# Last FFN phase: the final group's 2:4 selection in two column halves, per-tile down projection, normalisation, residual add and store, and the order of deferred steps against weight splits

A Trainium2 kernel in raw Bass, reviewed for correctness before it was run.

## The reference

~~~python
import numpy as np
import jax
import jax.numpy as jnp
def _softmax(x, axis=-1):
    return jax.nn.softmax(x, axis=axis)
def _gelu(x):
    return jax.nn.gelu(x, approximate=True)
def _silu(x):
    return jax.nn.silu(x)
def _sigmoid(x):
    return jax.nn.sigmoid(x)
def _layernorm(x, axis=-1, eps=1e-05):
    m = jnp.mean(x, axis=axis, keepdims=True)
    v = jnp.var(x, axis=axis, keepdims=True)
    return (x - m) / jnp.sqrt(v + eps)
def _scatter_add(tgt, idx, src, axis=0):
    return tgt.at[idx].add(src)
def _segment_sum(src, seg, n):
    return jax.ops.segment_sum(src, seg, n)
kernel_name = 'mk_sandwich_d2_jaxref_r4_a6207f'
def setup_inputs(seed: int=0):
    np.random.seed(seed)
    _w = jnp.asarray
    def _L0_attn_setup():
        import jax, jax.numpy as jnp
        import numpy as np
        import math
        EMBED_DIM = 512
        NUM_HEADS = 32
        GROUPS = 4
        HEAD_DIM = EMBED_DIM // NUM_HEADS
        HPG = NUM_HEADS // GROUPS
        key = jax.random.key(seed)
        k_x, k_wq, k_bq, k_wkv, k_bkv = jax.random.split(key, 5)
        B, L = (4, 1024)
        scale = 1.0 / math.sqrt(EMBED_DIM)
        return {'x': jax.random.normal(k_x, (B, L, EMBED_DIM), dtype=jnp.float32), 'Wq': jax.random.normal(k_wq, (EMBED_DIM, EMBED_DIM), dtype=jnp.float32) * scale, 'bq': jax.random.normal(k_bq, (EMBED_DIM,), dtype=jnp.float32) * 0.01, 'Wkv': jax.random.normal(k_wkv, (EMBED_DIM, 2 * HEAD_DIM * GROUPS), dtype=jnp.float32) * scale, 'bkv': jax.random.normal(k_bkv, (2 * HEAD_DIM * GROUPS,), dtype=jnp.float32) * 0.01}
    _L0_attn_in = _L0_attn_setup()
    def _L0_ffn_setup():
        import jax, jax.numpy as jnp
        import numpy as np
        EPS = 1e-08
        def _quantize(w):
            gamma = jnp.mean(jnp.abs(w))
            return jnp.clip(jnp.round(w / (gamma + EPS)), -1.0, 1.0)
        def _bitlinear(x, w):
            return jnp.matmul(x, _quantize(w).T)
        key = jax.random.key(seed)
        k1, k2, k3, k4 = jax.random.split(key, 4)
        d, h = (512, 1408)
        x = jax.random.normal(k1, (4, 512, d), dtype=jnp.float32)
        w1 = jax.random.normal(k2, (h, d), dtype=jnp.float32)
        w2 = jax.random.normal(k3, (h, d), dtype=jnp.float32)
        w3 = jax.random.normal(k4, (d, h), dtype=jnp.float32)
        return {'x': x, 'w1': w1, 'w2': w2, 'w3': w3}
    _L0_ffn_in = _L0_ffn_setup()
    def _L1_attn_setup():
        import jax, jax.numpy as jnp
        import numpy as np
        import math
        D_MODEL = 512
        N_HEADS = 16
        N_KV_HEADS = 4
        MAX_SEQ_LEN = 512
        ROPE_THETA = 10000.0
        DK = D_MODEL // N_HEADS
        B, T = (2, 512)
        def rope_tables(T, dk, theta, dtype=jnp.float32):
            pairs = jnp.arange(dk // 2, dtype=dtype)
            freqs = 1.0 / theta ** (2.0 * pairs / dk)
            pos = jnp.arange(T, dtype=dtype)
            angles = pos[:, None] * freqs[None, :]
            return (jnp.cos(angles), jnp.sin(angles))
        def apply_rope(t, cos, sin):
            te = t[..., 0::2]
            to = t[..., 1::2]
            oe = te * cos - to * sin
            oo = te * sin + to * cos
            return jnp.stack([oe, oo], axis=-1).reshape(t.shape)
        key = jax.random.key(seed)
        k1, k2, k3, k4 = jax.random.split(key, 4)
        s = 1.0 / math.sqrt(D_MODEL)
        x = jax.random.normal(k1, (B, T, D_MODEL), dtype=jnp.float32)
        q_w = jax.random.normal(k2, (D_MODEL, D_MODEL), dtype=jnp.float32) * s
        kv_w = jax.random.normal(k3, (2 * N_KV_HEADS * DK, D_MODEL), dtype=jnp.float32) * s
        c_w = jax.random.normal(k4, (D_MODEL, D_MODEL), dtype=jnp.float32) * s
        return {'x': x, 'q_w': q_w, 'kv_w': kv_w, 'c_w': c_w}
    _L1_attn_in = _L1_attn_setup()
    def _L1_ffn_setup():
        import jax, jax.numpy as jnp
        import numpy as np
        def _sparsify_2to4(h):
            B, S, I = h.shape
            g = h.reshape(B, S, I // 4, 4)
            a = jnp.abs(g)
            _, idx = jax.lax.top_k(a, 2)
            pos = jnp.arange(4)
            mask = (pos == idx[..., 0:1]) | (pos == idx[..., 1:2])
            return (g * mask.astype(g.dtype)).reshape(B, S, I)
        key = jax.random.key(seed)
        k1, k2, k3, k4 = jax.random.split(key, 4)
        B, S, H, I = (4, 512, 512, 2048)
        x = jax.random.normal(k1, (B, S, H), dtype=jnp.float32)
        w_gate = jax.random.normal(k2, (H, I), dtype=jnp.float32) / np.sqrt(H)
        w_up = jax.random.normal(k3, (H, I), dtype=jnp.float32) / np.sqrt(H)
        w_down = jax.random.normal(k4, (I, H), dtype=jnp.float32) / np.sqrt(I)
        return {'x': x, 'w_gate': w_gate, 'w_up': w_up, 'w_down': w_down}
    _L1_ffn_in = _L1_ffn_setup()
    _d = {'L0_attn_x': _L0_attn_in['x'], 'L0_attn_Wq': _L0_attn_in['Wq'], 'L0_attn_bq': _L0_attn_in['bq'], 'L0_attn_Wkv': _L0_attn_in['Wkv'], 'L0_attn_bkv': _L0_attn_in['bkv'], 'L0_ffn_w1': _L0_ffn_in['w1'], 'L0_ffn_w2': _L0_ffn_in['w2'], 'L0_ffn_w3': _L0_ffn_in['w3'], 'L1_attn_q_w': _L1_attn_in['q_w'], 'L1_attn_kv_w': _L1_attn_in['kv_w'], 'L1_attn_c_w': _L1_attn_in['c_w'], 'L1_ffn_w_gate': _L1_ffn_in['w_gate'], 'L1_ffn_w_up': _L1_ffn_in['w_up'], 'L1_ffn_w_down': _L1_ffn_in['w_down']}
    _x0 = _d['L0_attn_x']
    _d['L0_attn_x'] = jax.random.normal(jax.random.fold_in(jax.random.key(seed), 1), (2, 1024, 512), dtype=_x0.dtype)
    del _x0
    return _d
def reference(L0_attn_x, L0_attn_Wq, L0_attn_bq, L0_attn_Wkv, L0_attn_bkv, L0_ffn_w1, L0_ffn_w2, L0_ffn_w3, L1_attn_q_w, L1_attn_kv_w, L1_attn_c_w, L1_ffn_w_gate, L1_ffn_w_up, L1_ffn_w_down):
    def _L0_attn_ref(x, Wq, bq, Wkv, bkv):
        import jax, jax.numpy as jnp
        import numpy as np
        import math
        EMBED_DIM = 512
        NUM_HEADS = 32
        GROUPS = 4
        HEAD_DIM = EMBED_DIM // NUM_HEADS
        HPG = NUM_HEADS // GROUPS
        B, L, _ = x.shape
        q = (x @ Wq + bq).reshape(B, L, GROUPS, HPG, HEAD_DIM)
        kv = (x @ Wkv + bkv).reshape(B, L, GROUPS, 2, HEAD_DIM)
        k, v = (kv[:, :, :, 0], kv[:, :, :, 1])
        scores = jnp.einsum('blghd,blgd->blgh', q, k)[..., None] / math.sqrt(HEAD_DIM)
        attn = jax.nn.softmax(scores, axis=-1)
        out = attn * v[:, :, :, None, :]
        return out.reshape(B, L, EMBED_DIM)
    def _L0_ffn_ref(x, w1, w2, w3):
        import jax, jax.numpy as jnp
        import numpy as np
        EPS = 1e-08
        def _quantize(w):
            gamma = jnp.mean(jnp.abs(w))
            return jnp.clip(jnp.round(w / (gamma + EPS)), -1.0, 1.0)
        def _bitlinear(x, w):
            return jnp.matmul(x, _quantize(w).T)
        x1 = _bitlinear(x, w1)
        x2 = _bitlinear(x, w2)
        hidden = jax.nn.sigmoid(x1) * x2
        return _bitlinear(hidden, w3)
    def _L1_attn_ref(x, q_w, kv_w, c_w):
        import jax, jax.numpy as jnp
        import numpy as np
        import math
        D_MODEL = 512
        N_HEADS = 16
        N_KV_HEADS = 4
        MAX_SEQ_LEN = 512
        ROPE_THETA = 10000.0
        DK = D_MODEL // N_HEADS
        B, T = (2, 512)
        def rope_tables(T, dk, theta, dtype=jnp.float32):
            pairs = jnp.arange(dk // 2, dtype=dtype)
            freqs = 1.0 / theta ** (2.0 * pairs / dk)
            pos = jnp.arange(T, dtype=dtype)
            angles = pos[:, None] * freqs[None, :]
            return (jnp.cos(angles), jnp.sin(angles))
        def apply_rope(t, cos, sin):
            te = t[..., 0::2]
            to = t[..., 1::2]
            oe = te * cos - to * sin
            oo = te * sin + to * cos
            return jnp.stack([oe, oo], axis=-1).reshape(t.shape)
        Bx, Tx, _ = x.shape
        H, HKV, dk = (N_HEADS, N_KV_HEADS, DK)
        rep = H // HKV
        q = x @ q_w.T
        kv = x @ kv_w.T
        k, v = jnp.split(kv, 2, axis=-1)
        q = q.reshape(Bx, Tx, H, dk).transpose(0, 2, 1, 3)
        k = k.reshape(Bx, Tx, HKV, dk).transpose(0, 2, 1, 3)
        v = v.reshape(Bx, Tx, HKV, dk).transpose(0, 2, 1, 3)
        cos, sin = rope_tables(Tx, dk, ROPE_THETA, x.dtype)
        q = apply_rope(q, cos, sin)
        k = apply_rope(k, cos, sin)
        k_ctx = jnp.repeat(k, rep, axis=1)
        v_ctx = jnp.repeat(v, rep, axis=1)
        logits = jnp.einsum('bhqd,bhkd->bhqk', q, k_ctx) / math.sqrt(dk)
        row = jnp.arange(Tx)
        mask = jnp.where(row[None, :] > row[:, None], -jnp.inf, 0.0).astype(x.dtype)
        logits = logits + mask[None, None]
        probs = jax.nn.softmax(logits, axis=-1)
        out = jnp.einsum('bhqk,bhkd->bhqd', probs, v_ctx)
        out = out.transpose(0, 2, 1, 3).reshape(Bx, Tx, D_MODEL)
        return out @ c_w.T
    def _L1_ffn_ref(x, w_gate, w_up, w_down):
        import jax, jax.numpy as jnp
        import numpy as np
        def _sparsify_2to4(h):
            B, S, I = h.shape
            g = h.reshape(B, S, I // 4, 4)
            a = jnp.abs(g)
            _, idx = jax.lax.top_k(a, 2)
            pos = jnp.arange(4)
            mask = (pos == idx[..., 0:1]) | (pos == idx[..., 1:2])
            return (g * mask.astype(g.dtype)).reshape(B, S, I)
        h = jax.nn.silu(jnp.einsum('bsh,hi->bsi', x, w_gate)) * jnp.einsum('bsh,hi->bsi', x, w_up)
        h_sparse = _sparsify_2to4(h)
        return jnp.einsum('bsi,ih->bsh', h_sparse, w_down)
    x = L0_attn_x
    x = x + _layernorm(_L0_attn_ref(_layernorm(x, axis=-1), L0_attn_Wq, L0_attn_bq, L0_attn_Wkv, L0_attn_bkv), axis=-1)
    x = x + _layernorm(_L0_ffn_ref(_layernorm(x, axis=-1), L0_ffn_w1, L0_ffn_w2, L0_ffn_w3), axis=-1)
    x = x + _layernorm(_L1_attn_ref(_layernorm(x, axis=-1), L1_attn_q_w, L1_attn_kv_w, L1_attn_c_w), axis=-1)
    x = x + _layernorm(_L1_ffn_ref(_layernorm(x, axis=-1), L1_ffn_w_gate, L1_ffn_w_up, L1_ffn_w_down), axis=-1)
    return x
_drawn_inputs = setup_inputs
def setup_inputs(seed=0):
    import zlib
    import numpy as np
    out = dict(_drawn_inputs(seed))
    spreads = {}
    factors = {}
    for name, (base, spread) in spreads.items():
        noise = np.random.default_rng([zlib.crc32(name.encode()), seed]).standard_normal(out[name].shape)
        drawn = base * np.exp(spread * noise) if base else spread * noise
        out[name] = jnp.asarray(drawn.astype(out[name].dtype))
    for name, factor in factors.items():
        out[name] = (out[name] * factor).astype(out[name].dtype)
    return out
~~~

## The kernel before

This version passed the check below.

Parts that the change does not touch are left out, as marked.

~~~python
import numpy as np
import concourse.bass as bass
from concourse import mybir
from contextlib import ExitStack
F32 = mybir.dt.float32
F32R = mybir.dt.float32r
BF16 = mybir.dt.bfloat16
F16 = mybir.dt.float16
ALU = mybir.AluOpType
ACT = mybir.ActivationFunctionType
AX = mybir.AxisListType
class Queues:
    def __init__(self, sems):
        self.sems = sems
        self.work = {"pe": [], "act": [], "dve": [], "pool": [], "sp": []}
        self.count = {}
    def put(self, q, fn, waits=(), inc=True):
        done = None
        if inc:
            self.count[q] = self.count.get(q, 0) + 1
            done = (q, self.count[q])
        self.work[q].append((fn, [w for w in waits if w], (q, 1) if inc else None))
        return done
    def dma(self, q, out, in_, sem, waits=()):
        self.count[sem] = self.count.get(sem, 0) + 16
        self.work[q].append((lambda e: e.dma_start(out, in_), [w for w in waits if w], (sem, 16)))
        return (sem, self.count[sem])
    def replay(self, q, eng):
        seen = {}
        for fn, waits, inc in self.work[q]:
            for s, v in waits:
                if seen.get(s, 0) < v:
# ... lines 33 to 39 left out
class Ring:
# ... lines 41 to 44 left out
    def take(self):
        i = self.n % len(self.slots)
        self.n += 1
        waits, self.free[i] = self.free[i], None
        assert waits is not None, "a slot is taken again before its last reader is queued"
        return i, self.slots[i], waits
class Later:
    def __init__(self):
        self.now, self.due = 0, {}
    def __call__(self, steps, fn):
        self.due.setdefault(self.now + steps, []).append(fn)
    def tick(self):
        while self.due.get(self.now):
            self.due[self.now].pop(0)()
    def step(self):
        self.now += 1
def network(nc, x_d, Wq_d, bq_d, Wkv_d, bkv_d, w1_d, w2_d, w3_d, qw_d, kvw_d, cw_d, wg_d, wu_d, wd_d,
            cos_d, sin_d, out_d):
    T, D, NT = 2048, 512, 16
    L = 1024
    EPS = 1e-5
    XS = 2048.0
    HS = 64.0
    ISQ = float(1.0 / np.sqrt(32.0))
    SHIFT = float(14.0 * np.log(2.0) * np.sqrt(32.0))
    BIG = -1.0e30
    NH = 11
    HI_LAG, LO_LAG, PV_LAG, LEAD = 1, 2, 3, 24
    BASE = 16512
    xin = x_d.rearrange("b (t p) d -> p (b t) d", p=128)
    xout = out_d.rearrange("b (t p) d -> p (b t) d", p=128)
    xs_h = nc.dram_tensor("xs", (128, NT, D), F32, kind="Internal").ap()
    ys_h = nc.dram_tensor("ys", (128, NT, D), F32, kind="Internal").ap()
    ks_h = [nc.dram_tensor("ks%d" % b, (2, 64, 2, L), F32, kind="Internal").ap() for b in range(2)]
    qs_h = [[nc.dram_tensor("qs%d%d" % (b, f), (2, 128, 2, L), F32, kind="Internal").ap() for f in range(2)]
            for b in range(2)]
    ctx = ExitStack()
    with ctx:
# ... lines 83 to 86 left out
        sems = {n: ctx.enter_context(nc.semaphore("s_" + n)) for n in names}
        Q = Queues(sems)
        def at(name, shape, dt, kb):
            return nc.alloc_sbuf_tensor_at(name, shape, dt, offset=BASE + int(round(kb * 1024)))
        PS = ctx.enter_context(nc.psum_tensor("PS", [128, 8, 512], F32))
# ... lines 92 to 94 left out
        def tr(out, in_, ident, waits=(), inc=False):
            return Q.put("pe", lambda e: e.transpose(out, in_, ident), waits, inc)
        def act(out, in_, func, waits=(), scale=1.0, bias=0.0, acc=None):
            return Q.put("act", lambda e: e.activation(out, in_, func, scale=scale, bias=bias, accum_out=acc), waits)
        def tt(q, out, a, b, op, waits=()):
# ... lines 100 to 102 left out
        def ts1(q, out, a, s1, op0, waits=()):
            return Q.put(q, lambda e: e.tensor_scalar(out, a, s1, None, op0), waits)
        def stt(q, out, a, s, b, op0, op1, waits=()):
            return Q.put(q, lambda e: e.scalar_tensor_tensor(out=out, in0=a, scalar=s, in1=b, op0=op0, op1=op1), waits)
        def cp(q, out, a, waits=()):
            return Q.put(q, lambda e: e.tensor_copy(out, a), waits)
        def ms(q, out, v, waits=()):
            return Q.put(q, lambda e: e.memset(out, v), waits)
        def red(out, a, op, waits=(), absolute=None):
            return Q.put("dve", lambda e: e.tensor_reduce(out, a, AX.X, op, apply_absolute_value=absolute), waits)
        idf = at("idf", [128, 128], F32, 0)
# ... lines 114 to 118 left out
        SM = at("SM", [128, 1344], F32, 2.25)
# ... lines 120 to 129 left out
        t = ms("pool", mL[:, :], 0.0)
        def sel(out, op, fill, pat, cm, w):
            return Q.put("pool", lambda e: e.affine_select(out=out, in_=out, compare_op=op, fill=fill, base=0,
                                                           pattern=pat, channel_multiplier=cm), w)
# ... lines 134 to 139 left out
        t_ones = ms("dve", mhalf, -0.5)
        def stats(srcs, waits, eps):
            n = len(srcs)
            u = stn[0] % 4
# ... lines 144 to 146 left out
            for i in range(n):
                a = Q.put("dve", lambda e, i=i: e.bn_stats(st[:, 6 * i:6 * i + 6], srcs[i]), waits[i])
                b = Q.put("dve", lambda e, i=i: e.bn_aggr(mv[:, 2 * i:2 * i + 2], st[:, 6 * i:6 * i + 6]), [a])
            m3 = mv.rearrange("p (n two) -> p n two", two=2)
# ... lines 151 to 154 left out
            return [(rs[:, i:i + 1], nb[:, i:i + 1], d) for i in range(n)], b
        def norm(dst, src, rn, waits):
            return act(dst, src, ACT.Identity, [rn[2]] + list(waits), scale=rn[0], bias=rn[1])
        def transpose4(src, waits, bank):
# ... lines 159 to 174 left out
        QW = at("QW", [128, 2, 4, 2, 256], F32R, 8)
        KW = at("KW", [128, 2, 4, 2, 128], F32R, 24)
        VW = at("VW", [128, 2, 4, 128], F32R, 32)
        CWT = at("CWT", [128, 4, 512], F32, 36)
        COS = at("COS", [128, L], F32, 44)
        SIN = at("SIN", [128, L], F32, 48)
# ... lines 181 to 183 left out
        WQ = at("WQ", [128, 2, 4, 512], F32R, 118)
        WKV = at("WKV", [128, 2, 4, 128], F32R, 134)
# ... lines 186 to 192 left out
        BR = at("BR", [1, 640], F32, 168)
        BRH = at("BRH", [1, 2, 640], F32R, 170.5)
        raw = [at("raw0", [128, 5632], F32, 175.75), at("raw1", [128, 5632], F32, 8), at("raw2", [128, 5632], F32, 30)]
        WR = raw[2][:, 0:2560]
# ... lines 197 to 220 left out
        WT = {}
# ... lines 222 to 302 left out
        S = [dict() for _ in range(NT)]
# ... lines 304 to 373 left out
        def a11(i):
            t_x1[i] = tt("pool", xt(i), xt(i), yn1[:, i % 2, :], ALU.add, [S[i]["y"]])
            fr["yn1"][i % 2] = [t_x1[i]]
        def pipeline(stages, n, extra=None):
            for step in range(n + len(stages) - 1):
                for k in reversed(range(len(stages))):
# ... lines 380 to 395 left out
        SPLIT = 21
# ... lines 397 to 498 left out
        def ld(slot, dst, src, extra=()):
            t_rr[slot] = Q.dma("sp", dst, src, "d_rr%d" % slot, list(rr_done[slot]) + list(extra))
        def w_split(bank, f, parts, bi):
            for v, hi, lo in parts:
                th = act(hi, v, ACT.Copy, [f])
# ... lines 504 to 587 left out
        QG = at("QG", [98, 2, 4, L], F32R, 118)
        KG = at("KG", [98, 4, L], F32R, 150)
        VG = at("VG", [128, 8, 4, 98], BF16, 166)
        EX = at("EX", [128, 8, 512], F32, 52)
        PH = at("PH", [128, 8, 2, 512], F16, 68)
        OO = at("OO", [128, 8, 512], F32, 182.25)
# ... lines 594 to 596 left out
        MT = at("MT", [8, 2, 2, 128], F32R, 84)
        CW = qn[:, :, :, :].rearrange("p h a (b n) -> p h (a b) n", b=2)
# ... lines 599 to 603 left out
        OT = at("OT", [128, 2, 2, 4, 128], F32R, 174.25)
# ... lines 605 to 620 left out
        HI_DVE = ((1,), (1, 3, 6, 8))
        LO_DVE = ((0, 7), (0, 2, 5, 7, 10))
        def norm3(b, src, waits, banks, free, ringT=ringT):
            ring, R = Ring(banks), [dict() for _ in range(8)]
            ring.free = free
            def c2(i):
                ti, slot, tw = ringT.take()
                rs, nb, t = rn3[b][i]
                if b == 0 and i % 2:
                    t = ts("dve", slot, src[:, i, :], rs, nb, ALU.mult, ALU.add, [t] + tw)
                else:
                    t = norm(slot, src[:, i, :], rn3[b][i], tw)
                R[i]["t"] = ti, slot, t
            def c3(i):
# ... lines 635 to 646 left out
        ws_d = at("ws_d", [128, 7, 2, 512], F32R, 8)
        xb = [at("xb0", [128, 4, 512], F32, 36), at("xb1", [128, 4, 512], F32, 190.25)]
        sl4 = at("sl4", [128, 4, 512], F32, 44)
        xT4 = [at("xT4a", [128, 2, 4, 512], F32R, 52), at("xT4b", [128, 2, 4, 512], F32R, 86)]
        hm4 = at("hm4", [128, 2, 4, 512], F32, 68)
        ab4 = at("ab4", [128, 4, 512], F32, 182.25)
        HH4 = at("HH4", [128, 2, 4, 512], F32R, 102)
        ws_g = at("ws_g", [128, 4, 2, 512], F32R, 118)
        ws_u = at("ws_u", [128, 4, 2, 512], F32R, 134)
        rw4 = at("rw4", [128, 4, 2048], F32, 150)
        cm4 = at("cm4", [128, 7, 512], BF16, 198.25)
        wg_v = wg_d.rearrange("(c p) (G i) -> G p c i", p=128, G=4)
        wu_v = wu_d.rearrange("(c p) (G i) -> G p c i", p=128, G=4)
# ... lines 660 to 663 left out
        ringF = Ring([4, 5, 6, 7])
        ringT4 = Ring([0, 1, 2, 3])
        xb_free, xT4_free, hm_free = [[], []], [[], []], [[], []]
        y4_free = [[] for _ in range(4)]
        t_xb, t_xT4, t_out = {}, {}, []
        W4 = {}
        hold = {"ab": [], "cm": [], "HH": []}
        RAW = {}
        def w_ask(kind, n):
            if n >= 16:
                return
            G = n % 4
            ri, rs, rw = ringR.take()
            if kind == "d":
                src, dst = wd_v[G], rw4[:, rs, :]
            else:
                src = (wg_v if kind == "g" else wu_v)[G]
                dst = rw4[:, rs, :].rearrange("p (c i) -> p c i", c=4)
            RAW[(kind, n)] = (ri, rs, Q.dma("sp", dst, src, "d_rr%d" % rs, rw))
        def w_split4(kind, s_):
            n, r = s_ // 4, s_ % 4
# ... lines 685 to 689 left out
            if kind == "d":
                src = src[:, r * 512:(r + 1) * 512]
            else:
                src = src.rearrange("p (c g r) -> p r c g", c=4, r=4)[:, r]
                hi, lo = hi.rearrange("p (c g) -> p c g", c=4), lo.rearrange("p (c g) -> p c g", c=4)
            th = act(hi, src, ACT.Copy, [t] + ww)
            tl = tt("pool", lo, src, hi, ALU.subtract, [th, t] + ww)
            if r == 3:
                ringR.free[ri] = [tl]
            W4[(kind, s_)] = (ws, wi, [th, tl])
        def weights(s_):
# ... lines 701 to 708 left out
            if s_ < 63:
                w_split4("d", s_)
        def d_load(k):
            t_xb[k] = Q.dma("sp", xb[k % 2][:, :, :], ys_h[:, 4 * k:4 * k + 4, :], "d_xb%d" % (k % 2),
                            xb_free[k % 2] + [t_ys[2 * (k // 2) + 1]])
        def d_pre(k, rn=None):
            go, R = later, {}
            known, rn = rn is not None, rn or {}
            def p_stats(i):
                (rn[i],), _ = stats([xb[k % 2][:, i, :]], [[t_xb[k]]], EPS)
            def p_norm(i):
                xi, xslot, xw = ringT4.take()
                R[i] = xi, xslot, norm(sl4[:, xslot, :], xb[k % 2][:, i, :], rn[i], xw)
            def p_turn(i):
                xi, xslot, t = R[i]
                bi, bank, fw = ringF.take()
                tp = transpose4(sl4[:, xslot, :], [t] + fw, bank)
                tl = split4(bank, tp, xT4[k % 2][:, 0, :, i * 128:(i + 1) * 128],
                            xT4[k % 2][:, 1, :, i * 128:(i + 1) * 128], xT4_free[k % 2], 1.0)
                ringF.free[bi] = [tl]
                ringT4.free[xi] = [tp]
                t_xT4[k] = tl
            if not known:
                for i in range(4):
                    go(0, lambda i=i: p_stats(i))
            for i in range(4):
                go(1 + i // 2, lambda i=i: p_norm(i))
                if i % 2:
                    go(2 + i // 2, lambda i=i: (p_turn(i - 1), p_turn(i)))
        def d_up(k, G, r):
            xh, xl = xT4[k % 2][:, 0], xT4[k % 2][:, 1]
            par = (4 * k + G) % 2
            bb = []
            for kind in ("g", "u"):
                ws, wi, tw = W4[(kind, 16 * k + 4 * G + r)]
                bi, bank, fw = ringF.take()
                for c in range(4):
                    o = c * 128
                    t = lin3(PS[:, bank, :], (ws[:, 0, o:o + 128], ws[:, 1, o:o + 128]),
                             (xh[:, c, :], xl[:, c, :]), c == 0, c == 3, tw + [t_xT4[k]] + fw, inc=(c == 3))
                rings[kind].free[wi] = [t]
                bb.append((bi, bank, t))
            (gi, gb, tg), (ui, ub, tu) = bb
            si, ss, sw = ringT4.take()
            ta = act(sl4[:, ss, :], PS[:, gb, :], ACT.Silu, [tg] + sw)
            ringF.free[gi] = [ta]
            th = tt("dve", hm4[:, par, r, :], PS[:, ub, :], sl4[:, ss, :], ALU.mult,
                    [tu, ta] + hm_free[par])
            ringF.free[ui] = [th]
            ringT4.free[si] = [th]
            tb = act(ab4[:, r, :], hm4[:, par, r, :], ACT.Abs, [th] + hold["ab"])
            if r == 3 and G == 3:
                xT4_free[k % 2] = [tu]
            return tb
        def d_sparse(k, G, tb):
            a, par, st = ab4, (4 * k + G) % 2, {}
            c01, c02, c03, c12, c13, c23, s0 = (cm4[:, n, :] for n in range(7))
            h = hm4[:, par]
            def compare():
                tt("dve", cm4[:, 0:3, :], a[:, 0:1, :].broadcast_to([128, 3, 512]), a[:, 1:4, :], ALU.is_ge,
                   [tb] + hold["cm"])
                tt("dve", cm4[:, 3:5, :], a[:, 1:2, :].broadcast_to([128, 2, 512]), a[:, 2:4, :], ALU.is_ge)
                st["t"] = tt("dve", c23, a[:, 2, :], a[:, 3, :], ALU.is_ge)
                hold["ab"] = [st["t"]]
            def count():
                t = tt("dve", s0, c01, c02, ALU.add, [st["t"]])
                t = tt("dve", s0, s0, c03, ALU.add, [t])
                t = tt("dve", c03, c03, c13, ALU.add, [t])
                t3 = tt("dve", c03, c03, c23, ALU.add, [t])
                t = tt("dve", c13, c12, c13, ALU.add, [t3])
                t1 = tt("dve", c13, c13, c01, ALU.subtract, [t])
                t = tt("dve", c23, c23, c02, ALU.subtract, [t1])
                t2 = tt("dve", c23, c23, c12, ALU.subtract, [t])
                for n, (c, op, v) in enumerate(((s0, ALU.is_ge, 2.0), (c13, ALU.is_ge, 1.0), (c23, ALU.is_ge, 0.0),
                                                (c03, ALU.is_le, 1.0))):
                    st["t"] = stt("dve", h[:, n, :], c, v, h[:, n, :], op, ALU.mult, [t2])
                hold["cm"] = [st["t"]]
            def split():
                t1 = cp("dve", HH4[:, 0], h, [st["t"]] + hold["HH"])
                st["t2"] = tt("dve", HH4[:, 1], h, HH4[:, 0], ALU.subtract, [t1])
                hm_free[par] = [st["t2"]]
                ready[(k, G)] = st["t2"]
            later(0, compare)
            later(1, count)
            later(2, split)
        ready = {}
        def d_down(k, G):
            for r in range(4):
                ws, wi, tw = W4[("d", 16 * k + 4 * G + r)]
                for i in range(4):
                    sl = slice(i * 128, (i + 1) * 128)
                    t = lin3(PS[:, i, :], (HH4[:, 0, r, sl], HH4[:, 1, r, sl]), (ws[:, 0, :], ws[:, 1, :]),
                             G == 0 and r == 0, G == 3 and r == 3,
                             tw + [ready[(k, G)]] + (y4_free[i] if G == 0 and r == 0 else []),
                             inc=(r == 3 or i == 3))
                    if r == 3:
                        y4_done[i] = t
                rings["d"].free[wi] = [t]
            hold["HH"] = [t]
        y4_done = [None] * 4
        def d_post(k):
            rn = []
            for i in range(4):
                (r,), _ = stats([PS[:, i, :]], [[y4_done[i]]], EPS)
                rn.append(r)
            for i in range(4):
                yi, ys, yw = ringT4.take()
                t = norm(sl4[:, ys, :], PS[:, i, :], rn[i], yw)
                y4_free[i] = [t]
                t = tt("pool", xb[k % 2][:, i, :], xb[k % 2][:, i, :], sl4[:, ys, :], ALU.add, [t])
                ringT4.free[yi] = [t]
            def store():
                t_out.append(Q.dma("sp", xout[:, 4 * k:4 * k + 4, :], xb[k % 2][:, :, :], "d_out%d" % (k % 2), [t]))
                xb_free[k % 2] = [t_out[-1]]
            if k == 3:
                store()
            else:
                later(1, store)
                if k + 2 < 4:
                    later(5, lambda: d_load(k + 2))
        rn4 = {}
        def start4(att):
            for rg in list(rings.values()) + [ringR, ringT4]:
                rg.free = [list(att) for _ in rg.slots]
            xT4_free[0] = list(att)
            w_ask("g", 0)
            w_ask("u", 0)
            w_ask("d", 0)
            d_pre(0, rn4)
        def before4(step):
            later.tick()
            later.step()
            if 2 <= step < 7:
                w_split4(*(("g", 0), ("u", 0), ("g", 1), ("u", 1), ("g", 2))[step - 2])
        t_xT = [None] * 8
        pipeline(norm3(0, xc, end2, [4, 5, 6, 7], [ringB.free[i] for i in range(4)]), 8,
                 lambda step: b_post(3) if step == 7 else None)
        for i in range(4):
            bank_free[i] = y_free[i]
        post2 = counts()
        t_one = ms("pool", KG[96:98, :, :].bitcast(F32), 1.0, post2)
        t_vone = ms("pool", VG[:, :, :, 96:98], 1.0, [t_one])
        KGfree, VGfree = [t_one], [t_vone]
        qn_free = [t_xs[1]]
        for b in range(2):
            ring8 = Ring([4, 5, 6, 7, 0, 1, 2, 3])
            ring8.free = [bank_free[i] for i in ring8.slots]
            def rope(dst, W, sel_, waits, dfree, ring8, out):
                for tb in range(2):
                    sl = slice(tb * 512, (tb + 1) * 512)
                    pp, tm, bis = [], [], []
                    for par in range(2):
                        bi, bank, fw = ring8.take()
                        for c in range(4):
                            t = lin3(PS[:, bank, :], (W[:, 0, c, par, sel_], W[:, 1, c, par, sel_]),
                                     (xT3[:, 0, c, sl], xT3[:, 1, c, sl]), c == 0, c == 3,
                                     [t_xT[4 * tb + 3]] + list(waits) + fw, inc=(c == 3))
                        pp.append(PS[:, bank, :])
                        tm.append(t)
                        bis.append(bi)
                    cs, sn = COS[:, sl], SIN[:, sl]
                    for par in range(2):
                        ai, a_, aw = ringT.take()
                        ci, c_, cw = ringT.take()
                        A, B = a_, c_
                        t1 = tt("dve", A, pp[0], cs if par == 0 else sn, ALU.mult, [tm[0], t_cs[0]] + aw)
                        t2 = tt("dve", B, pp[1], sn if par == 0 else cs, ALU.mult, [tm[1]] + cw)
                        t3 = tt("dve", A, A, B, ALU.subtract if par == 0 else ALU.add, [t2])
                        th = act(dst[:, 0, par, sl], A, ACT.Copy, [t3] + dfree)
                        tl = tt("pool", dst[:, 1, par, sl], A, dst[:, 0, par, sl], ALU.subtract, [th, t3] + dfree)
                        ringT.free[ai] = [tl]
                        ringT.free[ci] = [t3]
                    ring8.free[bis[0]] = [t2]
                    ring8.free[bis[1]] = [t2]
                    out(tb, [tl, th])
            moved = {}
            def k_out(tb, ready):
                sl = slice(tb * 512, (tb + 1) * 512)
                for hl in range(2):
                    moved["k"] = Q.dma("sp", ks_h[b][hl, :, :, sl], qn[0:64, hl, :, sl].bitcast(F32), "d_wk", ready)
            rope(qn, KW, slice(0, 128), [t_cw["k"]], qn_free, ring8, k_out)
            tw_ = moved["k"]
            qn_free = [tw_]
            for piece, hl in enumerate((0, 0, 1)):
                t_K = Q.dma("sp", KG[32 * piece:32 * piece + 32, :, :].bitcast(F32),
                            ks_h[b][hl].rearrange("(g p) a n -> (p a) g n", g=4), "d_kn", [tw_] + KGfree)
            t_QG = {}
            def q_out(f, src):
                def out(tb, ready):
                    sl = slice(tb * 512, (tb + 1) * 512)
                    for hl in range(2):
                        moved[f] = Q.dma("sp", qs_h[b][f][hl, :, :, sl], src[:, hl, :, sl].bitcast(F32),
                                         "d_wq%d" % f, ready)
                return out
            def q_in(g, tw_, pieces=(0, 1, 2)):
                s = g % 2
                for piece in pieces:
                    hl = (0, 1, 0)[piece]
                    t_QG[g] = Q.dma("sp", QG[32 * piece:32 * piece + 32, s, :, :].bitcast(F32),
                                    qs_h[b][g // 2][hl, 64 * s:64 * s + 64].rearrange("(h p) a n -> (p a) h n", h=4),
                                    "d_q%d" % s, [tw_] + QGfree[s])
            rope(qm, QW, slice(0, 128), [t_cw["q"]], qm_free, ring8, q_out(0, qm))
            tq0 = moved[0]
            q_in(0, tq0)
            q_in(1, tq0)
            OO_free = [tq0]
            V_ = {i: {} for i in range(8)}
            def v1(i):
                bi, bank, fw = ring8.take()
                for c in range(4):
                    sl = slice(i * 128, (i + 1) * 128)
                    t = lin3(PS[:, bank, 0:128], (xT3[:, 0, c, sl], xT3[:, 1, c, sl]), (VW[:, 0, c], VW[:, 1, c]),
                             c == 0, c == 3, fw + [t_cw["v"], t_xT[i]], inc=(c == 3))
                V_[i]["b"] = bi, bank, t
            def v2(i):
                bi, bank, t = V_[i]["b"]
                p = PS[:, bank, 0:128].rearrange("p (g d) -> p g d", g=4)
                ti, slot, tw = ringT.take()
                r = slot[:, 0:128].rearrange("p (g d) -> p g d", g=4)
                a1_, a2_, a3_ = (VG[:, i, :, 32 * n:32 * n + 32] for n in range(3))
                t1 = act(a1_, p, ACT.Copy, [t] + VGfree)
                t2 = tt("dve", r, p, a1_, ALU.subtract, [t1] + tw)
                ring8.free[bi] = [t2]
                t3 = cp("dve", a2_, r, [t2])
                V_["t"] = tt("dve", a3_, r, a2_, ALU.subtract, [t3])
                ringT.free[ti] = [V_["t"]]
            pipeline([v1, v2], 8)
# ... lines 936 to 939 left out
            ringS.free = [bank_free[i] for i in range(4)]
            t_m, t_O, h_done = {}, [None, None], {}
            m_free = [[], [], [], []]
            def smax(h, u):
                g, hs = h // 4, h % 4
                i, k0 = units[u]
                W = (i + 1) * 128
# ... lines 947 to 954 left out
                def top():
                    t2 = red(mx[:, h % 4, i, k0 // 512:k0 // 512 + 1], PS[:, bank, 0:k1 - k0], ALU.max,
                             [t] + m_free[h % 4])
                    ringS.free[ri] = [t2]
                    if u == len(units) - 1:
                        m_rows(h, t2)
                later(1, top)
            def m_rows(h, t):
                m, n_ = mx[:, h % 4], negm[:, h % 4, :]
                g, hs, v = h // 4, h % 4, h % 2
                t = tt("dve", m[:, 4:8, 0], m[:, 4:8, 0], m[:, 4:8, 1], ALU.max, [t])
                t = ts("dve", n_, m[:, :, 0], -1.0, SHIFT, ALU.mult, ALU.add, [t])
                m_free[h % 4] = [t]
                def turn():
                    ri, bank, fw = ringS.take()
                    pt = PS[0:8, bank, 0:128]
                    t2 = tr(pt, n_, idf[:, :], [t] + fw, inc=True)
                    m_free[h % 4] = [t2]
                    def rows():
# ... lines 974 to 983 left out
            def st_chunk(h, ci):
                j, q0, q1 = chunks[ci]
                g, hs = h // 4, h % 4
                W = q1 - q0
# ... lines 988 to 1009 left out
                later(HI_LAG, high)
            def pv_chunk(h, j, q0, q1, v, hi_, ready):
                g = h // 4
                for qi in range(q0 // 128, q1 // 128):
# ... lines 1014 to 1016 left out
                    for hl in range(2):
                        t = mm(acc, PH[:, v, hl, off:off + 128], VG[:, j, g, 0:97],
                               j == 0 and qi % 4 == 0 and hl == 0, j == qi and hl == 1,
                               ready + [t_V] + (pv_free[bank] if j == 0 else []),
                               inc=(qi == q1 // 128 - 1 and hl == 1), free=True)
                ringH.free[hi_] = [t]
                for bank, jl in ((6, 3), (7, 7)):
                    if j == jl and (q1 // 128 - 1) // 4 == bank - 6:
                        def take(bank=bank, t=t):
                            P4 = PS[:, bank, :].rearrange("p (t n) -> p t n", t=4)
                            rd = rden[:, h % 2, bank - 6, :]
                            a = Q.put("dve", lambda e: e.reciprocal(rd, P4[:, :, 96]), [t])
                            o = OO[:, 4 * (bank - 6):4 * (bank - 6) + 4, h * 32:(h + 1) * 32]
                            c = red(o, P4[:, :, 0:96].rearrange("p t (n d) -> p t d n", n=3), ALU.add,
                                    [t] + OO_free)
                            pv_free[bank] = [c]
                            t_O[bank - 6] = tt("dve", o, o, rd.rearrange("p (t d) -> p t d", d=1)
                                               .broadcast_to([128, 4, 32]), ALU.mult, [a, c])
                        if j == 3:
                            later(1, take)
                        else:
                            take()
                if j == 7:
                    h_done[h] = t
            ring4 = Ring([4, 5, 6, 7])
            ring4.free = [bank_free[4 + i] for i in range(4)]
            rope(qn, QW, slice(128, 256), [t_cw["q"]], qn_free, ring4, q_out(1, qn))
            tq1 = moved[1]
            for n in range(LEAD):
                later.tick()
                smax(n // 12, n % 12)
                later.step()
            ringC = Ring([4, 5])
            ringC.free = [ring4.free[0], ring4.free[1]]
            pv_free = {6: ring4.free[2], 7: ring4.free[3]}
            ringE.free = [[("pe", Q.count["pe"])] for _ in range(8)]
            ringH.free = [[("pe", Q.count["pe"])] for _ in range(8)]
            for h in range(16):
                for ci in range(12):
                    if ci in (7, 9, 11) and h in (4, 8):
                        g = h // 4 + 1
                        QGfree[g % 2] = [h_done[h - 1]]
# ... lines 1059 to 1061 left out
                    if n < 192:
                        smax(n // 12, n % 12)
                    later.tick()
                    later.step()
                    if b == 0 and h == 12 and ci == 6:
                        t_xq = Q.dma("sp", xq[:, :, :], xs_h[:, 8:16, :], "d_xq", [h_done[11], t_xs[1]])
                    if b == 1 and h == 12 and ci == 6:
                        xb_free[0] = [tch, t_C]
                        d_load(0)
                    if b == 1 and h in (13, 14) and ci in (1, 7):
                        i = 2 * (h - 13) + ci // 6
                        (rn4[i],), _ = stats([xb[0][:, i, :]], [[t_xb[0]]], EPS)
                    if b == 0 and h in (13, 14) and ci in (1, 4, 7, 10):
                        i = 4 * (h - 13) + (ci - 1) // 3
                        (rn3[1][i],), _ = stats([xq[:, i, :]], [[t_xq]], EPS)
                    if h in (10, 11) and ci in (2, 8):
                        c = 2 * (h - 10) + ci // 6
                        tch = act(CW[:, 0, c], CWT[:, c, :], ACT.Copy, [tq1, t_cw["c"]])
                        t_C = tt("pool", CW[:, 1, c], CWT[:, c, :], CW[:, 0, c], ALU.subtract, [tch])
            while any(later.due.values()):
                later.tick()
                later.step()
            att = counts()
# ... lines 1085 to 1094 left out
            E = [dict() for _ in range(8)]
# ... lines 1096 to 1111 left out
            def e4(i):
                bi, bank, t = E[i]["p"]
                (E[i]["rn"],), _ = stats([PS[:, bank, :]], [[t]], EPS)
            def e5(i):
                bi, bank, _ = E[i]["p"]
                ti, slot, tw = ringN.take()
                t = norm(slot, PS[:, bank, :], E[i]["rn"], tw)
                ringP.free[bi] = [t]
                t = tt("pool", xc[:, i, :], xc[:, i, :], slot, ALU.add, [t] + xc_ready)
                ringN.free[ti] = [t]
                if i % 4 == 3:
                    t_ys.append(Q.dma("sp", ys_h[:, 8 * b + i - 3:8 * b + i + 1, :], xc[:, i - 3:i + 1, :],
                                      "d_ys%d" % b, [t]))
            es = [e1, e2, e3, e4, e5]
            if b == 1:
                start4(att)
                pipeline(es, 8, before4)
                break
            cs = norm3(1, xq, att, [4, 5, 6, 7], rest, ringN)
            t_xT[:] = [None] * 8
            def beside(step):
                for k in reversed(range(3)):
                    if 0 <= step - k < 8:
                        cs[k](step - k)
            pipeline(es, 8, beside)
            ringT.n = 0
            ringT.free = ringN.free + [[E[7]["p"][2]] for _ in range(5)]
            QGfree = [list(counts()), [h_done[15]]]
            KGfree, VGfree = [h_done[15]], [h_done[15]]
            qm_free = [E[7]["o"][2]]
            qn_free = [E[7]["p"][2]]
            for i in range(2):
                bank_free[i] = ringO.free[i]
                bank_free[2 + i] = ringP.free[i]
            xc_ready = [Q.dma("sp", xc[:, :, :], xs_h[:, 8:16, :], "d_xc", [t_ys[-1], t_xs[1]])]
        end3 = counts()
        xb_free[1], xT4_free[1] = list(end3), end3 + [t_ys[-1]]
        hm_free[:] = [list(end3), list(end3)]
        y4_free[:] = [list(end3) for _ in range(4)]
        ringR.free[3] = list(end3)
        hold.update(ab=list(end3), cm=list(end3), HH=list(end3))
        d_load(1)
        last = None
        for k in range(4):
            for G in range(4):
                for r in range(4):
                    weights(16 * k + 4 * G + r)
                    later.tick()
                    tb = d_up(k, G, r)
                    if last and r == (3 if k == 3 and G == 3 else 2):
                        d_down(*last)
                        if r == 3:
                            w_split4("d", 63)
                        if last[1] == 3:
                            d_post(last[0])
                    later.step()
                    if r == 3:
                        d_sparse(k, G, tb)
                        last = (k, G)
                    if G == 2 and r == 3 and k < 3:
                        d_pre(k + 1)
        for _ in range(3):
            later.tick()
            later.step()
        d_down(*last)
        d_post(3)
        Q.work["sp"].append((None, t_out[-2:], None))
        block = ctx.enter_context(nc.Block())
        @block.sync
        def _(e):
            Q.replay("sp", e)
        @block.scalar
        def _(e):
            Q.replay("act", e)
        @block.vector
        def _(e):
            Q.replay("dve", e)
        @block.gpsimd
        def _(e):
            Q.replay("pool", e)
        @block.tensor
        def _(e):
            Q.replay("pe", e)
_INS = ["L0_attn_x", "L0_attn_Wq", "L0_attn_bq", "L0_attn_Wkv", "L0_attn_bkv", "L0_ffn_w1", "L0_ffn_w2",
        "L0_ffn_w3", "L1_attn_q_w", "L1_attn_kv_w", "L1_attn_c_w", "L1_ffn_w_gate", "L1_ffn_w_up", "L1_ffn_w_down"]
def kernel(**inputs):
    import concourse.bacc as _bacc
    from concourse.bass_utils import run_bass_kernel_spmd as _run
    freqs = (np.float32(1.0) / np.float32(10000.0) ** (np.float32(2.0) * np.arange(16, dtype=np.float32)
                                                       / np.float32(32.0))).astype(np.float32)
    angles = np.arange(1024, dtype=np.float32)[None, :] * freqs[:, None]
    tables = {"cos_t": np.tile(np.cos(angles), (8, 1)), "sin_t": np.tile(np.sin(angles), (8, 1))}
    nc = _bacc.Bacc("TRN2", target_bir_lowering=False, num_devices=1)
    arrays, args = {}, []
    for name in _INS:
        a = np.ascontiguousarray(inputs[name])
        arrays["in_" + name] = a
        args.append(nc.dram_tensor("in_" + name, a.shape, mybir.dt.from_np(a.dtype), kind="ExternalInput").ap())
    for name in ("cos_t", "sin_t"):
        arrays[name] = tables[name]
        args.append(nc.dram_tensor(name, (128, 1024), F32, kind="ExternalInput").ap())
    args.append(nc.dram_tensor("out_0", (2, 1024, 512), F32, kind="ExternalOutput").ap())
    network(nc, *args)
    r = _run(nc, [arrays], core_ids=[0])
    return r.results[0]["out_0"]
~~~

## The change

The change shortens the tail of the kernel, where nothing is left to overlap with the last group's sparsification and down projection. For the last group, `d_sparse` works on two halves of 256 columns, so the down projection of the first two token tiles can start while the second half is still being selected. Each of the last four token tiles then gets its own down projection, statistics, normalisation, residual add on VectorE and store, instead of one store for all four. In the main loop the deferred steps are now queued ahead of the weight splits.

~~~diff
--- before.py
+++ after.py
@@ -759,16 +759,17 @@
             tb = act(ab4[:, r, :], hm4[:, par, r, :], ACT.Abs, [th] + hold["ab"])
             if r == 3 and G == 3:
                 xT4_free[k % 2] = [tu]
             return tb
-        def d_sparse(k, G, tb):
-            a, par, st = ab4, (4 * k + G) % 2, {}
-            c01, c02, c03, c12, c13, c23, s0 = (cm4[:, n, :] for n in range(7))
-            h = hm4[:, par]
+        def d_sparse(k, G, tb, part=0, parts=1):
+            par, st, W = (4 * k + G) % 2, {}, 512 // parts
+            cols = slice(part * W, (part + 1) * W)
+            a, cm, h = ab4[:, :, cols], cm4[:, :, cols], hm4[:, par, :, cols]
+            c01, c02, c03, c12, c13, c23, s0 = (cm[:, n, :] for n in range(7))
             def compare():
-                tt("dve", cm4[:, 0:3, :], a[:, 0:1, :].broadcast_to([128, 3, 512]), a[:, 1:4, :], ALU.is_ge,
+                tt("dve", cm[:, 0:3, :], a[:, 0:1, :].broadcast_to([128, 3, W]), a[:, 1:4, :], ALU.is_ge,
                    [tb] + hold["cm"])
-                tt("dve", cm4[:, 3:5, :], a[:, 1:2, :].broadcast_to([128, 2, 512]), a[:, 2:4, :], ALU.is_ge)
+                tt("dve", cm[:, 3:5, :], a[:, 1:2, :].broadcast_to([128, 2, W]), a[:, 2:4, :], ALU.is_ge)
                 st["t"] = tt("dve", c23, a[:, 2, :], a[:, 3, :], ALU.is_ge)
                 hold["ab"] = [st["t"]]
             def count():
                 t = tt("dve", s0, c01, c02, ALU.add, [st["t"]])
@@ -783,25 +784,31 @@
                                                 (c03, ALU.is_le, 1.0))):
                     st["t"] = stt("dve", h[:, n, :], c, v, h[:, n, :], op, ALU.mult, [t2])
                 hold["cm"] = [st["t"]]
             def split():
-                t1 = cp("dve", HH4[:, 0], h, [st["t"]] + hold["HH"])
-                st["t2"] = tt("dve", HH4[:, 1], h, HH4[:, 0], ALU.subtract, [t1])
+                t1 = cp("dve", HH4[:, 0, :, cols], h, [st["t"]] + hold["HH"])
+                st["t2"] = tt("dve", HH4[:, 1, :, cols], h, HH4[:, 0, :, cols], ALU.subtract, [t1])
                 hm_free[par] = [st["t2"]]
-                ready[(k, G)] = st["t2"]
+                for i in range(4 * part // parts, 4 * (part + 1) // parts):
+                    ready[(k, G, i)] = st["t2"]
+            if parts > 1:
+                compare()
+                count()
+                split()
+                return
             later(0, compare)
             later(1, count)
             later(2, split)
         ready = {}
-        def d_down(k, G):
+        def d_down(k, G, tiles=range(4)):
             for r in range(4):
                 ws, wi, tw = W4[("d", 16 * k + 4 * G + r)]
-                for i in range(4):
+                for i in tiles:
                     sl = slice(i * 128, (i + 1) * 128)
                     t = lin3(PS[:, i, :], (HH4[:, 0, r, sl], HH4[:, 1, r, sl]), (ws[:, 0, :], ws[:, 1, :]),
                              G == 0 and r == 0, G == 3 and r == 3,
-                             tw + [ready[(k, G)]] + (y4_free[i] if G == 0 and r == 0 else []),
-                             inc=(r == 3 or i == 3))
+                             tw + [ready[(k, G, i)]] + (y4_free[i] if G == 0 and r == 0 else []),
+                             inc=(r == 3 or i == tiles[-1]))
                     if r == 3:
                         y4_done[i] = t
                 rings["d"].free[wi] = [t]
             hold["HH"] = [t]
@@ -819,14 +826,11 @@
                 ringT4.free[yi] = [t]
             def store():
                 t_out.append(Q.dma("sp", xout[:, 4 * k:4 * k + 4, :], xb[k % 2][:, :, :], "d_out%d" % (k % 2), [t]))
                 xb_free[k % 2] = [t_out[-1]]
-            if k == 3:
-                store()
-            else:
-                later(1, store)
-                if k + 2 < 4:
-                    later(5, lambda: d_load(k + 2))
+            later(1, store)
+            if k + 2 < 4:
+                later(5, lambda: d_load(k + 2))
         rn4 = {}
         def start4(att):
             for rg in list(rings.values()) + [ringR, ringT4]:
                 rg.free = [list(att) for _ in rg.slots]
@@ -1154,10 +1158,10 @@
         last = None
         for k in range(4):
             for G in range(4):
                 for r in range(4):
+                    later.tick()
                     weights(16 * k + 4 * G + r)
-                    later.tick()
                     tb = d_up(k, G, r)
                     if last and r == (3 if k == 3 and G == 3 else 2):
                         d_down(*last)
                         if r == 3:
@@ -1165,18 +1169,28 @@
                         if last[1] == 3:
                             d_post(last[0])
                     later.step()
                     if r == 3:
-                        d_sparse(k, G, tb)
+                        if (k, G) == (3, 3):
+                            d_sparse(k, G, tb, 0, 2)
+                            d_sparse(k, G, tb, 1, 2)
+                        else:
+                            d_sparse(k, G, tb)
                         last = (k, G)
                     if G == 2 and r == 3 and k < 3:
                         d_pre(k + 1)
         for _ in range(3):
             later.tick()
             later.step()
-        d_down(*last)
-        d_post(3)
-        Q.work["sp"].append((None, t_out[-2:], None))
+        for i in range(4):
+            d_down(3, 3, [i])
+            (r_,), _ = stats([PS[:, i, :]], [[y4_done[i]]], EPS)
+            yi, ys, yw = ringT4.take()
+            t = norm(sl4[:, ys, :], PS[:, i, :], r_, yw)
+            t = tt("dve", xb[1][:, i, :], xb[1][:, i, :], sl4[:, ys, :], ALU.add, [t])
+            ringT4.free[yi] = [t]
+            t_out.append(Q.dma("sp", xout[:, 12 + i, :], xb[1][:, i, :], "d_out1", [t]))
+        Q.work["sp"].append((None, t_out, None))
         block = ctx.enter_context(nc.Block())
         @block.sync
         def _(e):
             Q.replay("sp", e)
~~~

## The check

The check is the build for the chip, then a run in the instruction-level simulator with its race detector on. The run must end, and the outputs must be finite and agree with the reference within bounds. The ways it can end:

A. it passes
B. a data race: two accesses to the same memory (SBUF, PSUM or DRAM) that nothing orders, a PSUM bank conflict among them
C. a semaphore race: a wait that different increments can meet, or an increment or clear that is not ordered with a wait and can change what the wait sees
D. deadlock or hang: instructions wait on each other for ever, whether the build finds the cycle, the simulator stops, or the run times out
E. NaN or inf turns up in an output or on the way
F. wrong values: finite, but they differ from the reference by more than the check allows
G. a read of memory that was never written or still holds another tile's data, or an access out of bounds
H. the build refuses the kernel: no space, an operand or instruction that the hardware rules do not allow, or a check of the builder such as low-precision accumulation
I. the chip stops the program with an error

## The review, before the run

**Queue model.** Every token comes from an earlier `put` or `dma`, so each wait names something already queued. Moving `later.tick()` before `weights(...)` cannot create a cycle. The deferred steps take `ringF` and `ringT4`, while `w_ask` and `w_split4` take `ringR` and the weight rings. `tick` still precedes `d_up`, so `hold["ab"]` is current when the next Abs is queued.

**Split selection.** With `parts=2`, W is 256, and `a`, `cm` and `h` are matching column slices. The broadcasts become `[128, 3, W]` and `[128, 2, W]`. `compare` waits for `tb`, the last Abs on ScalarE, which covers the earlier Abs instructions and the writes to `h`. The two halves touch disjoint columns of `cm4`, `hm4` and `HH4`.

`hold["cm"]` comes from group (3,2), whose `count` ran at r=1. `hold["HH"]` comes from `d_down(3, 2)`, queued at r=3 before `d_sparse`. Both are set in time.

**`ready` keys.** Part 0 sets tiles 0 and 1 (columns 0–255), and part 1 sets tiles 2 and 3. `d_down` reads columns `i*128` onward, so the keys agree. With `parts=1` all four keys are set.

**Down projection per tile.** With `tiles=[i]`, `tiles[-1]` is i, so every r increments and `t` is always a token. The "d" weights 60–63 stay in their slots because nothing takes that ring again; split 63 is queued at r=3. Start is false at G=3, so banks 0–3 keep accumulating.

**PSUM.** Statistics and norm of tile i read bank i after `y4_done[i]`. PE is then on bank i+1. No bank is shared.

**Residual and slots.** VectorE writes `xb[1]` after waiting for the norm on ScalarE. That norm follows the earlier `p_norm` reads on the same engine. VectorE had already waited for `t_xb[3]` in `p_stats`. The four `ringT4.take()` calls get four slots whose readers are queued. The number of `stats` calls is unchanged.

**Stores.** `xout[:, 12 + i, :]` and `xb[1][:, i, :]` are both 128×512, and each waits for its add. The stores do not overlap in memory.

**Least trusted: the semaphore `d_out1`.** The store of k=1 brings it to 16, and `d_load(3)` waits for that. The tail then issues four DMAs on the same semaphore, giving tokens 32, 48, 64 and 80. None waits for the previous one; each waits only for its VectorE add.

The last line is `Q.work["sp"].append((None, t_out, None))`. `replay` walks the waits in order under `if seen.get(s, 0) < v`. SP has seen 16, so it most likely emits waits for 32, 48, 64 and 80 in turn. The lines that emit them are not shown, but nothing visible reduces the list to one maximum.

At the wait for 32, all four DMAs may be in flight. Any one completion, or a mix of partial ones, can reach 32; 48 and 64 have the same ambiguity. The Trainium skill's page "DMA: Bandwidth & Descriptors" says completion is not FIFO per issuing engine and asks for one semaphore per in-flight slot. Only 80 needs all four, so the data would be right, but a detector that asks which increment meets each wait should object.

The old code avoids this everywhere. `d_kn`, `d_wk` and `d_q%d` carry several DMAs but are waited for only at the batch total. `d_load` waits for `t_ys[2 * (k // 2) + 1]`, the second store of each pair, even where the first would cover its data. The old ending waited once per output semaphore.

The change passes if the detector treats DMAs of one queue as ordered or if `replay` merges waits.

**Numerics.** The arithmetic is the same; only the engine of the final add changes.

Chances: A 31%, B 4%, C 57%, D 1%, E 1%, F 2%, G 1%, H 2%, I 1%.

Forecast: C

## The result

The version failed with a semaphore race.

~~~text
SemaphoreRace: SP (I-471) waits for semaphore $132 s_d_out1 >= 32, which can be met by SP (I-461) (incremented it to 32) and also by SP (I-467) (incremented it to 80): on hardware the wait may pass after either.
~~~

## The repair

A later version passed the same check. Against the failing version:

~~~diff
--- before.py
+++ after.py
@@ -1154,20 +1154,20 @@
         y4_free[:] = [list(end3) for _ in range(4)]
         ringR.free[3] = list(end3)
         hold.update(ab=list(end3), cm=list(end3), HH=list(end3))
         d_load(1)
         last = None
         for k in range(4):
             for G in range(4):
                 for r in range(4):
                     later.tick()
+                    tb = d_up(k, G, r)
                     weights(16 * k + 4 * G + r)
-                    tb = d_up(k, G, r)
                     if last and r == (3 if k == 3 and G == 3 else 2):
                         d_down(*last)
                         if r == 3:
                             w_split4("d", 63)
                         if last[1] == 3:
                             d_post(last[0])
                     later.step()
                     if r == 3:
                         if (k, G) == (3, 3):
@@ -1183,19 +1183,19 @@
             later.step()
         for i in range(4):
             d_down(3, 3, [i])
             (r_,), _ = stats([PS[:, i, :]], [[y4_done[i]]], EPS)
             yi, ys, yw = ringT4.take()
             t = norm(sl4[:, ys, :], PS[:, i, :], r_, yw)
             t = tt("dve", xb[1][:, i, :], xb[1][:, i, :], sl4[:, ys, :], ALU.add, [t])
             ringT4.free[yi] = [t]
             t_out.append(Q.dma("sp", xout[:, 12 + i, :], xb[1][:, i, :], "d_out1", [t]))
-        Q.work["sp"].append((None, t_out, None))
+        Q.work["sp"].append((None, [t_out[2], t_out[-1]], None))
         block = ctx.enter_context(nc.Block())
         @block.sync
         def _(e):
             Q.replay("sp", e)
         @block.scalar
         def _(e):
             Q.replay("act", e)
         @block.vector
         def _(e):
~~~

## Which parts matter

Each of these was run through the same check:

- only the part of the repair at lines 1163 to 1164 (from `weights(16 * k + 4 * G + r)`) of the failing version: failed with a semaphore race, as before
- only the part of the repair at lines 1192 to 1192 (from `Q.work["sp"].append((None, t_out, None))`) of the failing version: passed the check

## Why

**The cause.** Two lines meet in the new tail. Inside the per-tile loop, `t_out.append(Q.dma("sp", xout[:, 12 + i, :], xb[1][:, i, :], "d_out1", [t]))` puts four stores on one semaphore. After the loop, `Q.work["sp"].append((None, t_out, None))` makes SP wait for every entry of `t_out`. Before the change the last block had one store, and SP waited only for `t_out[-2:]`.

**The arithmetic.** `Q.dma` adds 16 to the count of its semaphore at each call. `d_post` runs for k = 0, 1 and 2 and names its semaphore `"d_out%d" % (k % 2)`. The list therefore begins with `d_out0` 16, `d_out1` 16 and `d_out0` 32. The four tail stores append `d_out1` 32, 48, 64 and 80.

SP has already waited for `d_out1` at 16, because `d_load(3)` carries `xb_free[1]`, the store of k = 1. Each tail store waits only for its own VectorE add. Nothing makes SP wait for one tail store before it issues the next, so all four can be in flight together.

At the end SP comes to the value 32 on `d_out1`. Before any tail store lands the counter stands at 16, and each store adds 16, so any of the four that finishes first brings it to 32. The message says this with the two ends of the set. I-461 "incremented it to 32", which is the first tail store's value. I-467 "incremented it to 80", which is the fourth's. Either could be the one that lets I-471 pass.

The tokens 48 and 64 have the same defect by the same arithmetic; the message names only 32. The value 80 does not: five stores of 16 make 80, so it is reached only when all of them have completed.

**The repair.** The line that matters is `Q.work["sp"].append((None, [t_out[2], t_out[-1]], None))`. `t_out[2]` is `d_out0` at 32, the store of k = 2, for which no later load waits. `t_out[-1]` is `d_out1` at 80, the total. The intermediate waits are gone, and both remaining values have a single meaning. This part alone passed the check.

It drops waits that protected nothing and keeps those that establish that all outputs have landed. The four stores still share one semaphore and can still overlap. That is sound here because SP waits only for their total.

The other part, which puts `d_up` before `weights`, has nothing to do with the fault. Applied alone, it failed with a semaphore race as before.

**Not settled.** Whether one semaphore per tail store would also pass was not run. Why the tool prints I-467 and not the stores between is not shown.

## On a chip

Probably no harm here: by the code, the waits for 32, 48 and 64 guard no use of data, and SP goes on to wait for 80, which needs every store. The ambiguity itself is real on a chip, since the skill page on DMA says completion is not FIFO per issuing engine, so a read or reuse gated on 32 could act on a store that had not landed. No chip run is shown.

## The review in hindsight

The review found the fault and chose the right letter. The deciding step was to count the values on `d_out1`: "The tail then issues four DMAs on the same semaphore, giving tokens 32, 48, 64 and 80", together with "None waits for the previous one". It then read the final line as a list of separate waits and saw that "Only 80 needs all four".

Comparing with the old code supported this: batches such as `d_kn` are waited for only at their total, and the old ending waited once per output semaphore. The two escapes it left open, a detector that orders DMAs of one queue and a `replay` that merges waits, were fairly stated, since part of `replay` is left out. The message closes both: a wait for 32 was emitted, and the tool does not take the four stores as ordered. No real flaw stands out.

## What to carry to other kernels

When one DMA is cut into several on the same semaphore, list every value that is waited for and ask which increments could reach it. With several DMAs in flight on one semaphore, a value short of the total of all that may have been issued before the wait passes does not tell which of them have landed, even though they were issued in order on one queue. Check a closing wait that grows from a few tokens to a whole list: waiting for more tokens is not automatically safer, and the final total may already cover them.
